# A change to a kernel

A Trainium2 kernel in raw Bass. Each change is traced through the code before it is run; then its result is given, and at the end why.

## The inputs

The reference program's inputs, by name, type and shape:

~~~text
x: float32 [3327, 256]
adj: int32 [3327, 3327]
L0_gnn_W: float32 [256, 256]
L0_gnn_r: float32 [512, 1]
L0_ffn_gate_w: float32 [256, 8]
L0_ffn_gate_b: float32 [8]
L0_ffn_W1: float32 [8, 256, 512]
L0_ffn_b1: float32 [8, 512]
L0_ffn_W2: float32 [8, 512, 256]
L0_ffn_b2: float32 [8, 256]
L1_gnn_weight: float32 [256, 256]
L1_gnn_weight_u: float32 [4, 64, 1]
L1_gnn_weight_v: float32 [4, 64, 1]
L1_gnn_bias: float32 [1, 256]
L1_gnn_proj_w: float32 [256, 256]
L1_gnn_proj_b: float32 [256]
L1_ffn_Wr: float32 [256, 8]
L1_ffn_br: float32 [8]
L1_ffn_ln_g: float32 [8, 256]
L1_ffn_ln_b: float32 [8, 256]
L1_ffn_W1: float32 [8, 256, 1024]
L1_ffn_b1: float32 [8, 1024]
L1_ffn_W2: float32 [8, 1024, 256]
L1_ffn_b2: float32 [8, 256]
~~~

## The kernel

This version passes the check below. Parts that the changes do not touch are left out, as marked.

~~~python
from contextlib import ExitStack
import concourse.bass as bass
from concourse import mybir
ALU = mybir.AluOpType
ACT = mybir.ActivationFunctionType
F32 = mybir.dt.float32
BF16 = mybir.dt.bfloat16
U8 = mybir.dt.uint8
I8 = mybir.dt.int8
U32 = mybir.dt.uint32
F8 = mybir.dt.float8e4
F8W = mybir.dt.float8e5
I32 = mybir.dt.int32
AXX = mybir.AxisListType.X
P = 128
NODES = 3327
T = 26
NP = T * P
D = 256
KC = D // P
VW = 260
E = 8
EPS = 1e-5
SLOPE = 0.2
PAIRS = T // 2
RUN_TILES = 2 * T + E - 1
SLOT_TILES = RUN_TILES
assert RUN_TILES % 4 == 3
MASK_AT = 0
MASK_WORDS = NP * T // 4
V_AT = MASK_AT + MASK_WORDS
WORK_AT = V_AT + T * VW
# ... lines 33 to 39 stand in the diff
    def __init__(self, heads, bins, width):
        self.H = heads
        self.HD = D // heads
        self.B = bins
        self.W = width
        self.NQ = 3 if heads > 1 else 2
        self.blocks = NP // width
        self.tail = NP - self.blocks * width
# ... lines 48 to 50 left out
def program(nc, x_in, adjT, w0T, w0, r0, w1, w1T, uv1, proj_wT, bias1, proj_b1,
# ... lines 52 to 54 left out
    with ctx:
        def sb(name, shape, dt=F32):
            return ctx.enter_context(nc.sbuf_tensor(name, shape, dt))
        def sem(name):
            held.append(nc.alloc_semaphore(name=name))
            return held[-1]
        held = []
        def hand_over():
            got, ones_ = list(held), list(start_at_one)
            held.clear()
            start_at_one.clear()
            return got, ones_
        bank = [ctx.enter_context(nc.psum_tensor(f"bank{i}", [P, 512], F32)) for i in range(8)]
        X = sb("X", [P, T * D])
        arena = sb("arena", [P, ARENA])
        def words(start, n):
            return arena[:, start:start + n]
        mask = words(MASK_AT, MASK_WORDS).bitcast(U8)
        V = words(V_AT, T * VW)
        ident = sb("ident", [P, P])
        zeros = sb("zeros", [P, 512], BF16)
        bin_no = sb("bin_no", [P, 64])
        stats = sb("stats", [P, T * 6])
        mv = sb("mv", [P, T * 3])
        rstd = sb("rstd", [P, T])
        s_all = sb("s_all", [P, 2 * 4 * T])
        reach = sb("reach", [P, 8])
        reach_all = sb("reach_all", [P, 8])
        bin_w = sb("bin_w", [P, 4])
        s_min = sb("s_min", [P, 4])
        top_add = sb("top_add", [P, 4])
        edges = sb("edges", [P, 128])
        found = sb("found", [P, 4 * T])
        m_row = sb("m_row", [P, 4 * T])
        q_cols = sb("q_cols", [P, 3 * 4 * T])
        d_all = sb("d_all", [P, 4 * T])
# ... lines 91 to 94 left out
        earlier = sb("earlier", [P, P], BF16)
# ... lines 96 to 98 left out
        ones_t = sb("ones_t", [P, T])
# ... lines 100 to 104 left out
        den = sb("den", [P, 16])
        rden = sb("rden", [P, 16])
# ... lines 107 to 113 stand in the diff
                             x_in[g * PAIRS * P:(g + 1) * PAIRS * P, :].rearrange("(t p) d -> p t d", p=P)
                             ).then_inc(x_loaded, 16)
        spare_clean = sem("spare_clean")
        xe_clean = sem("xe_clean")
        id_zero = sem("id_zero")
        tri_base = sem("tri_base")
        def constants_gpsimd(pool):
            pool.memset(ident[:, :], 0.0).then_inc(id_zero, 1)
# ... lines 122 to 138 left out
            pool.memset(ones_t[:, :], 1.0).then_inc(const_ready, 1)
            pool.iota(row_id[:, :], [[P, T]], base=1, channel_multiplier=1,
                      allow_small_or_imprecise_dtypes=True).then_inc(const_ready, 1)
# ... lines 142 to 164 stand in the diff
                H, B = L.H, L.B
                k = WORK_AT
                self.w_cols = H * L.HD + 2 * H
                self.wmat = words(k, KC * self.w_cols)
                k += KC * self.w_cols
                self.wT = words(k, KC * D)
# ... lines 171 to 190 stand in the diff
                k += 8
                self.best = words(k, 1)
                k += 1
                self.qt = words(k, L.NQ * P)
# ... lines 195 to 205 stand in the diff
                    self.live = [words(k + s * H * L.W // 4, H * L.W // 4).bitcast(U8) for s in range(2)]
                    k += 2 * H * L.W // 4
# ... lines 208 to 213 stand in the diff
                    self.exp_bank = [bank[4 + h] for h in range(4)]
# ... lines 215 to 219 left out
                self.stat = sem(tag + "stat")
# ... lines 221 to 226 left out
                self.reach_part = sem(tag + "reach_part")
# ... lines 228 to 242 left out
                self.bin_steps = sem(tag + "bin_steps")
# ... lines 244 to 249 stand in the diff
                self.exps = sem(tag + "exps")
                self.qt_ready = sem(tag + "qt_ready")
                self.qt_copied = sem(tag + "qt_copied")
                self.q_stored = sem(tag + "q_stored")
# ... lines 254 to 256 left out
                self.rows_loaded = [sem(f"{tag}rows_loaded{s}") for s in range(2)]
                self.rows_free = [sem(f"{tag}rows_free{s}") for s in range(2)]
                self.prob_ready = [sem(f"{tag}prob_ready{s}") for s in range(self.slots)]
# ... lines 260 to 268 left out
                self.out_ready = sem(tag + "out_ready")
                self.x_added = sem(tag + "x_added")
# ... lines 271 to 307 left out
            def values_vector(self, v):
# ... lines 309 to 324 left out
                def norm(i, s):
                    t = 2 * i + s
                    v.wait_ge(self.tp_ready[s], i + 1)
                    v.tensor_scalar(self.xn[s], X[:, at(t * D, D)], mv[:, at(t, 1)], rstd[:, at(t, 1)],
                                    ALU.subtract, ALU.mult).then_inc(self.xn_ready[s], 1)
                def keep(i, s):
# ... lines 331 to 333 left out
                    if H > 1:
                        v.tensor_copy(V[:, at(t * VW, VW)].rearrange("p (h n) -> p h n", n=65)[:, :, 0:64],
                                      vb[:, 0:D].rearrange("p (h n) -> p h n", n=64))
                        v.tensor_tensor(X[:, at(t * D, D)], X[:, at(t * D, D)], self.pbias[:, 0:D],
                                        ALU.add).then_inc(self.pb, 1)
                        v.wait_ge(self.pb, t + 2)
                        v.tensor_tensor(X[:, at(t * D, D)], bank[5 + s][:, 0:D], X[:, at(t * D, D)], ALU.add)
                    else:
                        v.tensor_copy(V[:, at(t * VW, D)], vb[:, 0:D])
                    v.tensor_copy(s_cols[:, at(t, 1), :], vb[:, D:D + 2 * H].rearrange("p (o q) -> p o q", o=1)
# ... lines 344 to 353 stand in the diff
                layer_norm_sqrt(a, self)
                with a.Fori(0, PAIRS) as i:
# ... lines 356 to 359 left out
            def values_tensor(self, pe):
                L, H = self.L, self.L.H
# ... lines 362 to 452 left out
            def own_row_tensor(self, pe):
                HT = self.L.H * T
# ... lines 455 to 457 left out
            def own_row_scalar(self, a):
                HT = self.L.H * T
                a.wait_ge(self.own_turned, 1)
                a.copy(self.own, bank[0][0:HT, 0:P]).then_inc(self.own_copied, 1)
            def own_row_sync(self, sp):
                HT = self.L.H * T
# ... lines 464 to 466 left out
            def reach_tensor(self, pe):
                H2 = 2 * self.L.H
                pe.wait_ge(self.reach_part, 2)
                pe.transpose(bank[7][0:H2, 0:P], reach[:, 0:H2], ident[:, :]).then_inc(self.reach_turned, 1)
# ... lines 471 to 474 left out
            def count_pairs(self, eng, body):
                with eng.Fori(0, PAIRS // 2) as g:
                    for half in range(2):
                        body(2 * g + half, g, half)
# ... lines 479 to 485 stand in the diff
                               ).then_inc(self.conv_a[s], 1)
# ... lines 487 to 493 stand in the diff
                                      mask[:, at((2 * pair + s) * NP + self.CA, NP - self.CA)]
                                      ).then_inc(self.conv_v[s], 1)
                self.count_pairs(v, body)
            def count_tensor(self, pe):
                H, B = self.L.H, self.L.B
                HB = H * B
                per = 512 // HB
                nb = -(-T // per)
                pe.wait_ge(self.edge_ready, H)
# ... lines 503 to 515 left out
            def rows_vector(self, v):
                L, H, B = self.L, self.L.H, self.L.B
                HB, HT = H * B, H * T
# ... lines 519 to 550 left out
            def rows_scalar(self, a):
                HT = self.L.H * T
                a.activation(d_all[:, 0:HT], s_all[:, 0:HT], ACT.Exp, scale=SLOPE)
                a.wait_ge(self.m_steps, 4)
                a.activation(q_cols[:, HT:2 * HT], q_cols[:, HT:2 * HT], ACT.Exp).then_inc(self.exps, 1)
            def rows_tensor(self, pe):
                HT = self.L.H * T
                pe.wait_ge(self.exps, 1)
                pe.wait_ge(self.cpos_done, 1)
                for q in range(2):
                    pe.transpose(bank[q][0:HT, 0:P], q_cols[:, q * HT:(q + 1) * HT], ident[:, :]
                                 ).then_inc(self.qt_ready, 1)
            def rows_sync(self, sp):
                HT = self.L.H * T
                sp.wait_ge(self.qt_copied, 2)
# ... lines 566 to 571 stand in the diff
                        body(2 * bp + r, bp, r, self.nt)
                body(self.L.blocks, self.L.blocks // 2, 0, self.L.tail // P)
            def attend_sync(self, sp):
                L = self.L
                q_all = qd[0:L.NQ * L.H * T, :].rearrange("(r t) p -> r (t p)", t=T)
                def body(b, bp, r, nt):
                    sp.wait_ge(self.rows_free[r], bp + 1)
                    w = nt * P
                    sp.dma_start(self.rows[r].rearrange("p (q w) -> p q w", w=L.W)[:, :, 0:w],
                                 q_all[:, at(b * L.W, w)].partition_broadcast(P)).then_inc(self.rows_loaded[r], 16)
                self.each_block(sp, body)
            def attend_scalar(self, a):
                L, H = self.L, self.L.H
                def body(b, bp, r, nt):
# ... lines 586 to 594 left out
            def attend_vector(self, v):
                L, H, W = self.L, self.L.H, self.L.W
# ... lines 597 to 643 left out
            def attend_tensor(self, pe):
                L, H, W = self.L, self.L.H, self.L.W
                cols = H * (L.HD + 1)
                def body(b, bp, r, nt):
# ... lines 648 to 650 left out
                    with pe.Fori(0, PAIRS) as i:
                        for s in range(2):
                            c = 2 * i + s
                            pe.wait_ge(self.prob_ready[s], b * PAIRS + i + 1)
                            for n in range(nt):
                                for h in range(H):
                                    hw = L.HD + 1
                                    last = pe.matmul(bank[n][:, h * hw:(h + 1) * hw],
                                                     self.prob[s][:, h * W + n * P:h * W + (n + 1) * P],
                                                     V[:, at(c * VW + h * hw, hw)],
# ... lines 661 to 698 stand in the diff
                    v.wait_ge(self.b_done, b + 1)
                    for n in range(nt):
# ... lines 701 to 760 stand in the diff
                    sp.dma_start(xd[at(i * 2 * P, 2 * P), :].rearrange("(t p) d -> p t d", p=P),
                                 X[:, at(i * 2 * D, 2 * D)].rearrange("p (t d) -> p t d", d=D)
                                 ).then_inc(self.x_kept, 16)
                sp.wait_ge(self.x_kept, 16 * PAIRS)
        class Signed:
            W = 512
            NT = W // P
            BLOCKS = NP // W
            STEP = 4
            STEPS = T // STEP
            HC = 65
            KW = 3 * HC
# ... lines 773 to 811 left out
            def each_block(self, eng, body):
                with eng.Fori(0, self.BLOCKS // 2) as j:
                    for r in range(2):
                        body(j, r, self.NT)
                body(self.BLOCKS // 2, 0, self.NT // 2)
# ... lines 817 to 820 left out
                    def body(j, r, nt):
                        sp.wait_ge(self.row_used[r], h * (4 - r) + j + 1)
                        sp.dma_start(self.row[r][:, 0:nt * P],
                                     flat[at(((2 * H + h) * T) * P + (2 * j + r) * self.W, nt * P)]
                                     .partition_broadcast(P)).then_inc(self.row_loaded[r], 16)
# ... lines 826 to 1047 left out
        class Experts:
# ... lines 1049 to 1145 left out
                self.stat = sem(tag + "stat")
# ... lines 1147 to 1153 left out
                self.exps = sem(tag + "exps")
# ... lines 1155 to 1182 left out
            def route_sync(self, sp, gate_w, gate_b, b1m, w2m, total, ln):
# ... lines 1184 to 1205 left out
                if self.second_norm:
                    sp.dma_start(self.b1, b1m).then_inc(self.b_loaded, 16)
# ... lines 1208 to 1214 stand in the diff
                    n[0] += 1
                    ins.then_inc(r, 1)
                    v.wait_ge(r, n[0])
                scale = rstd[:, :]
                if self.second_norm:
# ... lines 1220 to 1222 left out
                    v.tensor_scalar(self.scale_x, self.scale_x, EPS, None, ALU.add).then_inc(self.var_ready, 1)
                    v.wait_ge(self.sd_ready, 2)
                    step(v.reciprocal(self.scale_x, self.scale_x))
                    scale = self.scale_x
# ... lines 1227 to 1360 left out
            def route_tensor(self, pe):
# ... lines 1362 to 1369 left out
                def logits_of(i, s):
                    pe.wait_ge(self.xt_ready[s], i + 2)
                    for k in range(KC):
# ... lines 1373 to 1378 stand in the diff
                        turn(i + s, 1 - s)
# ... lines 1380 to 1520 left out
            def tiles_vector(self, v):
                v.wait_ge(self.b_loaded, 32)
                def tile(i, s):
# ... lines 1524 to 1528 left out
                    v.tensor_tensor(self.ysum[s], bank[5 + s][:, 0:D], self.b2[:, at(e * D, D)], ALU.add
                                    ).then_inc(self.ysum_ready, 1)
# ... lines 1531 to 1547 stand in the diff
        def layer_norm_stats(v, sems, nth=1, done=False):
            if not done:
                with v.Fori(0, 2) as half:
                    for q in range(PAIRS):
                        t = half * PAIRS + q
                        v.bn_stats(stats[:, at(t * 6, 6)], X[:, at(t * D, D)]).then_inc(sems.stat, 1)
            v.wait_ge(sems.stat, T * nth)
# ... lines 1555 to 1575 left out
        A0 = Attention(L0, "a0_")
        a0_sems, a0_ones = hand_over()
        def give_ones(eng, sems):
            for free in sems:
                eng.sem_inc(free, 1)
        with nc.Block() as block:
            @block.sync
            def _(sp):
                loads_sync(sp)
                give_ones(sp, a0_ones[0::2])
            @block.scalar
            def _(a):
                A0.values_sync(a)
            @block.tensor
            def _(pe):
                give_ones(pe, a0_ones[1::2])
# ... lines 1592 to 1650 stand in the diff
            with nc.Block() as block:
                @block.sync
                def _(sp):
                    X_.route_sync(sp, gate_w, gate_b, b1m, w2m, totals[0], ln)
                @block.gpsimd
                def _(pool):
                    X_.route_gpsimd(pool)
                @block.vector
                def _(v):
                    X_.route_vector(v)
                @block.scalar
                def _(a):
                    X_.route_scalar(a)
                @block.tensor
                def _(pe):
                    X_.route_tensor(pe)
            with nc.Block() as block:
                @block.sync
                def _(sp):
                    give_ones(sp, next_ones)
                    X_.tiles_sync(sp, w1m, b1m, b2m)
                @block.gpsimd
                def _(pool):
                    X_.tiles_gpsimd(pool, totals)
                @block.vector
                def _(v):
                    X_.tiles_vector(v)
                @block.scalar
                def _(a):
                    X_.tiles_scalar(a)
                @block.tensor
                def _(pe):
                    X_.tiles_tensor(pe)
# ... lines 1684 to 1693 left out
            def _(sp):
                A1.back_load(sp, 0)
                give_ones(sp, q1_ones)
                A1.own_row_sync(sp)
            @block.vector
            def _(v):
                A1.back_vector(v)
                A1.values_vector(v)
                A1.reach_vector(v)
                A1.far_vector(v)
            @block.scalar
            def _(a):
                A1.back_load(a, 1)
                A1.values_sync(a)
                A1.values_scalar(a)
                A1.own_row_scalar(a)
            @block.tensor
            def _(pe):
                A1.values_tensor(pe)
                A1.reach_tensor(pe)
                A1.own_row_tensor(pe)
# ... lines 1715 to 1720 left out
            def _(sp):
                with sp.If(sp.value_load(is_far[0:1, 0:1], min_val=0, max_val=1) > 0):
                    A1.rows_sync(sp)
                    A1.attend_sync(sp)
                with sp.Else():
                    Q1.row_sync(sp)
                give_ones(sp, x1_ones)
            @block.vector
            def _(v):
                with v.If(v.value_load(is_far[0:1, 0:1], min_val=0, max_val=1) > 0):
                    A1.bins_vector(v)
                    A1.count_vector(v)
                    A1.rows_vector(v)
                    A1.attend_vector(v)
                with v.Else():
                    Q1.split_vector(v)
            @block.scalar
            def _(a):
                with a.If(a.value_load(is_far[0:1, 0:1], min_val=0, max_val=1) > 0):
                    A1.count_scalar(a)
                    A1.rows_scalar(a)
                    A1.attend_scalar(a)
                with a.Else():
                    Q1.sign_scalar(a)
# ... lines 1745 to 1764 left out
    adjT = np.zeros((NP, NP), np.int32)
    adjT[:NODES, :NODES] = np.asarray(adj).T
    for n in range(NODES, NP):
        adjT[n, n] = 1
# ... lines 1769 to 1802 left out
    qd = nc.dram_tensor("qd", (3 * 4 * T, P), F32, kind="Internal").ap()
    xd = nc.dram_tensor("xd", (NP + P, D), F32, kind="Internal").ap()
    xe = nc.dram_tensor("xe", (NP + P, D), F32, kind="Internal").ap()
    xs = nc.dram_tensor("xs", (NP + P, D), F32, kind="Internal").ap()
# ... lines 1807 to 1809 left out
~~~

## The check

Each version is built for the chip and then run in the instruction-level simulator with its race detector on. The run must end, and the outputs must be finite and agree with the reference within bounds. A version can fail by a data race, a semaphore race, a deadlock, NaN or inf, wrong values, a read of memory that it has not written, or a refusal by the build. The simulator fills memory that was never written with NaN and refuses most reads of bytes that still belong to an earlier tile.

## Change 1, to the kernel above

~~~diff
--- before.py
+++ after.py
@@ -33,7 +33,11 @@
 ARENA = 44184
 QUICK_REACH = 60.0
 STEEP = 2.0 ** 100
-QUICK_SPAN = 75.0
+QUICK_SPAN = 10.0
+IDLE_PRODUCTS = 32
+IN_VALUES = 6
+SIDES = (0, 12, T)
+GROUPS = ((0, 12), (12, 21), (21, T))
 def at(start, size):
     return bass.ds(start, size)
 class Layer:
@@ -107,7 +111,7 @@
         start_at_one = []
         x_loaded = sem("x_loaded")
         const_ready = sem("const_ready")
-        mask_loaded = [sem("mask_loaded0"), sem("mask_loaded1")]
+        mask_loaded = [sem(f"mask_loaded{k}") for k in range(3)]
         def loads_sync(sp):
             for g in range(2):
                 sp.dma_start(X[:, g * PAIRS * D:(g + 1) * PAIRS * D].rearrange("p (t d) -> p t d", d=D),
@@ -142,23 +146,30 @@
             pool.iota(spare_row[:, :], [[1, 1]], base=NP + 1, channel_multiplier=1,
                       allow_small_or_imprecise_dtypes=True).then_inc(const_ready, 1)
         CONSTS = 10
+        mask_ready = sem("mask_ready")
         def mask_loads_gpsimd(pool, weights_loaded):
             pool.wait_ge(weights_loaded, 48)
             pool.wait_ge(x_loaded, 32)
-            def load(pair, slot):
-                for half in range(2):
-                    c = 2 * pair + half
-                    pool.dma_start(mask[:, at(c * NP, NP)].rearrange("p (a n) -> p a n", a=2),
-                                   adjT[at(c * P, P), :].rearrange("p (a n) -> p a n", a=2)
-                                   ).then_inc(mask_loaded[slot], 16)
-            load(0, 0)
-            load(1, 1)
-            with pool.Fori(0, PAIRS // 2 - 1) as g:
-                for slot in range(2):
-                    pool.wait_ge(mask_loaded[slot], 32 * g + 32)
-                    load(2 * g + 2 + slot, slot)
-            pool.wait_ge(mask_loaded[0], 32 * 6)
-            load(PAIRS - 1, 0)
+            m8 = mask.rearrange("p (c n) -> p c n", c=T)
+            def load(k):
+                side, c = k // PAIRS, 2 * (k % PAIRS)
+                a, b = SIDES[side] * P, SIDES[side + 1] * P
+                if k >= 3:
+                    pool.wait_ge(mask_loaded[k % 3], 16 * (k // 3))
+                pool.dma_start(m8[:, c:c + 2, a:b],
+                               adjT[c * P:(c + 2) * P, a:b].rearrange("(c p) n -> p c n", p=P)
+                               ).then_inc(mask_loaded[k % 3], 16)
+            for k in range(2 * PAIRS):
+                load(k)
+        def first_shift(v, k):
+            w = words(MASK_AT, MASK_WORDS).bitcast(U32).rearrange("p (c w) -> p c w", c=T)[
+                :, 2 * k:2 * k + 2, 0:SIDES[1] * P // 4]
+            v.wait_ge(mask_loaded[k % 3], 16 * (k // 3 + 1))
+            v.tensor_scalar(w, w, 3, None, ALU.logical_shift_left).then_inc(mask_ready, 1)
+        def second_shift(v, c):
+            w = words(MASK_AT, MASK_WORDS).bitcast(U32)[
+                :, at(c * (NP // 4) + SIDES[1] * P // 4, (T - SIDES[1]) * P // 4)]
+            v.tensor_scalar(w, w, 3, None, ALU.logical_shift_left).then_inc(mask_ready, 1)
         class Attention:
             def __init__(self, L, tag):
                 self.L, self.tag = L, tag
@@ -171,20 +182,23 @@
                 k += KC * D
                 self.attn_vec = words(k, KC * 2 * H)
                 k += KC * 2 * H
-                self.proj = words(k, KC * D)
-                k += KC * D
-                self.pbias = words(k, 2 * D)
-                k += 2 * D
+                if H > 1:
+                    self.proj = words(k, KC * D)
+                    k += KC * D
+                    self.pbias = words(k, 2 * D)
+                    k += 2 * D
                 self.xn = [words(k + s * D, D) for s in range(2)]
                 k += 2 * D
                 self.xt = [words(k + s * D, D) for s in range(2)]
                 k += 2 * D
-                self.conv = [words(k + s * NP // 2, NP // 2).bitcast(BF16) for s in range(2)]
-                k += NP
+                if H > 1:
+                    self.conv = [words(k + s * NP // 2, NP // 2).bitcast(BF16) for s in range(2)]
+                    k += NP
                 self.above = words(k, T * H * B // 2).bitcast(BF16)
                 k += T * H * B // 2
-                self.cpos = words(k, T * H * B)
-                k += T * H * B
+                n_cpos = T * H * B if H > 1 else 12 * B
+                self.cpos = words(k, n_cpos)
+                k += n_cpos
                 self.ones_row = words(k, P)
                 k += P
                 self.diag = words(k, 8)
@@ -195,11 +209,12 @@
                 self.own = words(k, P)[0:L.H * T, :]
                 k += L.NQ * P
                 assert k <= ARENA, (tag, k)
-                k = WORK_AT
+                if H > 1:
+                    k = WORK_AT
                 RW = L.NQ * H * L.W
                 self.rows = [words(k + r * RW, RW) for r in range(2)]
                 k += 2 * RW
-                self.slots = 2 if H > 1 else 4
+                self.slots = 2 if H > 1 else self.RING
                 self.prob = [words(k + s * H * L.W, H * L.W) for s in range(self.slots)]
                 k += self.slots * H * L.W
                 if H > 1:
@@ -208,6 +223,8 @@
                 else:
                     self.attn_out = words(k, T * D)
                     k += T * D
+                    self.exp_spare = words(k, 1)
+                    k += 1
                 assert k <= ARENA, (tag, k)
                 self.nt = L.W // P
                 if H > 1:
@@ -244,6 +261,7 @@
                 self.edge_ready = sem(tag + "edge_ready")
                 self.above_ready = sem(tag + "above_ready")
                 self.cpos_done = sem(tag + "cpos_done")
+                self.counted = sem(tag + "counted")
                 self.found_done = sem(tag + "found_done")
                 self.top_done = sem(tag + "top_done")
                 self.m_steps = sem(tag + "m_steps")
@@ -344,10 +362,16 @@
                                   ).then_inc(self.vp_free[s], 1)
                 for s in range(2):
                     norm(0, s)
-                with v.Fori(0, PAIRS - 1) as i:
+                alone = PAIRS - 1 if H > 1 else PAIRS - 1 - IN_VALUES
+                with v.Fori(0, alone) as i:
                     for s in range(2):
                         norm(i + 1, s)
                         keep(i, s)
+                for i in range(alone, PAIRS - 1):
+                    for s in range(2):
+                        norm(i + 1, s)
+                        keep(i, s)
+                    first_shift(v, i - alone)
                 for s in range(2):
                     keep(PAIRS - 1, s)
             def values_scalar(self, a):
@@ -479,7 +503,6 @@
                 body(PAIRS - 1, PAIRS // 2, 0)
             def count_scalar(self, a):
                 def body(pair, g, half):
-                    a.wait_ge(mask_loaded[half], 32 * (g + 1))
                     for s in range(2):
                         a.wait_ge(self.conv_used[s], pair + 1)
                         a.copy(self.conv[s][:, 0:self.CA], mask[:, at((2 * pair + s) * NP, self.CA)]
@@ -487,7 +510,6 @@
                 self.count_pairs(a, body)
             def count_vector(self, v):
                 def body(pair, g, half):
-                    v.wait_ge(mask_loaded[half], 32 * (g + 1))
                     for s in range(2):
                         v.wait_ge(self.conv_used[s], pair + 1)
                         v.tensor_copy(self.conv[s][:, self.CA:NP],
@@ -566,6 +588,110 @@
                 sp.dma_start(qd[0:2 * HT, :].rearrange("(q r) p -> r q p", r=HT),
                              self.qt[0:HT, 0:2 * P].rearrange("r (q p) -> r q p", p=P)).then_inc(self.q_stored, 16)
                 sp.wait_ge(self.q_stored, 16)
+            def group_columns(self, g):
+                t0, t1 = GROUPS[g]
+                if g == 0:
+                    return [bank[5 + (t - t0) // 8][:, at((t - t0) % 8 * 64, 64)] for t in range(t0, t1)]
+                return [bank[3 + (t - t0) // 3][:, at(D + 1 + (t - t0) % 3 * 64, 64)] for t in range(t0, t1)]
+            def group_count(self, pe, g, c):
+                t0 = GROUPS[g][0]
+                for n, col in enumerate(self.group_columns(g)):
+                    a = c * NP + (t0 + n) * P
+                    last = pe.matmul(col, mask.bitcast(F8)[:, a:a + P],
+                                     self.above[:, at(c * self.L.B, self.L.B)],
+                                     start=False, stop=False, skip_group_check=True)
+                return last
+            def first_count_tensor(self, pe):
+                pe.wait_ge(self.edge_ready, 1)
+                for b in (5, 6):
+                    pe.matmul(bank[b][:, :], zeros[:, 0:P], zeros[:, :], start=True, stop=True)
+                pe.wait_ge(self.above_ready, 1)
+                for c in range(T):
+                    if c % 2 == 0:
+                        pe.wait_ge(mask_ready, c // 2 + 1)
+                    last = self.group_count(pe, 0, c)
+                last.then_inc(self.counted, 1)
+                pe.wait_ge(self.exps, 1)
+                t0, t1 = GROUPS[0]
+                for q in range(2):
+                    pe.transpose(bank[7][0:t1 - t0, q * P:(q + 1) * P], q_cols[:, q * T + t0:q * T + t1], ident[:, :]
+                                 ).then_inc(self.qt_ready, 1)
+            def group_found(self, v, g):
+                t0, t1 = GROUPS[g]
+                n, B = t1 - t0, self.L.B
+                per = 8 if g == 0 else 3
+                first = 5 if g == 0 else 3
+                at_ = 0 if g == 0 else D + 1
+                for b in range(-(-n // per)):
+                    w = min(per, n - b * per) * B
+                    v.tensor_scalar(self.cpos[:, b * per * B:b * per * B + w], bank[first + b][:, at_:at_ + w], 0.0,
+                                    None, ALU.is_gt).then_inc(self.cpos_done, 1)
+            CPOS = (2, 5, 7)
+            def group_rows(self, v, g):
+                t0, t1 = GROUPS[g]
+                n, B = t1 - t0, self.L.B
+                v.wait_ge(self.cpos_done, self.CPOS[g])
+                f, m, si = found[:, t0:t1], m_row[:, t0:t1], s_all[:, T + t0:T + t1]
+                v.tensor_reduce(f, self.cpos[:, 0:n * B].rearrange("p (t b) -> p t b", b=B), AXX, ALU.add
+                                ).then_inc(self.found_done, 1)
+                v.wait_ge(self.found_done, g + 1)
+                v.tensor_scalar(m, f, bin_w[:, 0:1], top_add[:, 0:1], ALU.mult, ALU.add).then_inc(self.top_done, 1)
+                v.wait_ge(self.top_done, g + 1)
+                v.tensor_tensor(m, si, m, ALU.add).then_inc(self.m_steps, 1)
+                v.wait_ge(self.m_steps, 4 * g + 1)
+                v.scalar_tensor_tensor(out=f, in0=m, scalar=SLOPE, in1=m, op0=ALU.mult, op1=ALU.max
+                                       ).then_inc(self.m_steps, 1)
+                v.wait_ge(self.m_steps, 4 * g + 2)
+                v.tensor_tensor(q_cols[:, t0:t1], si, f, ALU.subtract).then_inc(self.m_steps, 1)
+                v.scalar_tensor_tensor(out=q_cols[:, T + t0:T + t1], in0=si, scalar=SLOPE, in1=f,
+                                       op0=ALU.mult, op1=ALU.subtract).then_inc(self.m_steps, 1)
+            def first_rows_vector(self, v):
+                for k in range(IN_VALUES, PAIRS):
+                    first_shift(v, k)
+                v.wait_ge(self.counted, 1)
+                self.group_found(v, 0)
+                self.group_rows(v, 0)
+                t0, t1 = GROUPS[0]
+                for q in range(2):
+                    v.wait_ge(self.qt_ready, q + 1)
+                    v.tensor_copy(self.qt[0:t1 - t0, q * P:(q + 1) * P], bank[7][0:t1 - t0, q * P:(q + 1) * P]
+                                  ).then_inc(self.qt_copied, 1)
+            def group_scalar(self, a, g):
+                t0, t1 = GROUPS[g]
+                a.wait_ge(self.m_steps, 4 * g + 4)
+                a.activation(q_cols[:, T + t0:T + t1], q_cols[:, T + t0:T + t1], ACT.Exp).then_inc(self.exps, 1)
+            def first_rows_scalar(self, a):
+                a.wait_ge(self.reach_part, 2)
+                a.activation(d_all[:, 0:T], s_all[:, 0:T], ACT.Exp, scale=SLOPE)
+                self.group_scalar(a, 0)
+            def group_sync(self, sp, g):
+                t0, t1 = GROUPS[g]
+                if g == 0:
+                    sp.wait_ge(self.qt_copied, 2)
+                    sp.dma_start(qd[0:2 * T, :].rearrange("(q r) p -> r q p", r=T)[t0:t1],
+                                 self.qt[0:t1 - t0, 0:2 * P].rearrange("r (q p) -> r q p", p=P)
+                                 ).then_inc(self.q_stored, 16)
+                    sp.wait_ge(self.q_stored, 16)
+                    return
+                sp.wait_ge(self.exps, g + 1)
+                for q in range(2):
+                    sp.dma_start(qd[q * T + t0:q * T + t1, :].rearrange("t p -> p t"),
+                                 q_cols[:, q * T + t0:q * T + t1], allow_slow_non_contiguous=True
+                                 ).then_inc(self.q_stored, 16)
+                sp.wait_ge(self.q_stored, 16 + 32 * g)
+            def single_sync(self, sp):
+                L = self.L
+                q_all = qd[0:2 * T, :].rearrange("(r t) p -> r (t p)", t=T)
+                self.group_sync(sp, 0)
+                for b in range(L.blocks + 1):
+                    r, w = b % 2, L.W if b < L.blocks else L.tail
+                    if b == 4:
+                        self.group_sync(sp, 1)
+                    if b == 7:
+                        self.group_sync(sp, 2)
+                    sp.wait_ge(self.rows_free[r], b // 2 + 1)
+                    sp.dma_start(self.rows[r].rearrange("p (q w) -> p q w", w=L.W)[:, :, 0:w],
+                                 q_all[:, b * L.W:b * L.W + w].partition_broadcast(P)).then_inc(self.rows_loaded[r], 16)
             def each_block(self, eng, body):
                 with eng.Fori(0, self.L.blocks // 2) as bp:
                     for r in range(2):
@@ -661,38 +787,72 @@
                                                      start=False, stop=False, skip_group_check=True)
                             last.then_inc(self.prob_used[s], 1)
                 self.each_block(pe, body)
+            RING = 8
             def each_chunk(self, eng, body):
-                with eng.Fori(0, T // 4) as i:
-                    for q in range(4):
-                        body(4 * i + q, q, i)
-                for q in range(T % 4):
-                    body(T // 4 * 4 + q, q, T // 4)
+                R = self.RING
+                with eng.Fori(0, T // R) as i:
+                    for q in range(R):
+                        body(R * i + q, q, i)
+                for q in range(T % R):
+                    body(T // R * R + q, q, T // R)
+            def ring_uses(self, q):
+                return T // self.RING + (q < T % self.RING)
+            def gelu_pairs(self, a, first, last):
+                for i in range(first, last):
+                    o = self.attn_out[:, i * 2 * D:(i + 1) * 2 * D]
+                    a.activation(o, o, ACT.Gelu).then_inc(self.out_ready, 1)
             def single_scalar(self, a):
-                def body(b, bp, r, nt):
-                    a.wait_ge(self.rows_loaded[r], 16 * (bp + 1))
+                def block_of(b, nt):
+                    r = b % 2
+                    a.wait_ge(self.rows_loaded[r], 16 * (b // 2 + 1))
                     def chunk(c, q, i):
-                        s, used = q % 2, b * PAIRS + 2 * i + q // 2
+                        s, used = q % 2, b * PAIRS + self.RING // 2 * i + q // 2
                         a.wait_ge(self.exp_used[s], used + 1)
                         a.activation(self.exp_bank[s][:, 0:nt * P], self.rows[r][:, 0:nt * P], ACT.Exp,
                                      bias=s_all[:, at(c, 1)]).then_inc(self.exp_ready[s], 1)
                     self.each_chunk(a, chunk)
-                self.each_block(a, body)
-            def single_vector(self, v):
-                L, W, nt_ = self.L, self.L.W, self.nt
-                def larger(b, r, nt, c, q, i):
-                    w, s, used = nt * P, q % 2, b * PAIRS + 2 * i + q // 2
-                    v.wait_ge(self.prob_used[q], b * (7 - q // 2) + i + 1)
+                def exp_again():
+                    a.activation(self.exp_spare, ones_t[:, 0:1], ACT.Exp)
+                for b in range(3):
+                    block_of(b, self.nt)
+                self.group_scalar(a, 1)
+                block_of(3, self.nt)
+                a.wait_ge(self.banks_free[0], 3)
+                self.gelu_pairs(a, 0, 4)
+                exp_again()
+                block_of(4, self.nt)
+                self.group_scalar(a, 2)
+                for b in range(5, 7):
+                    block_of(b, self.nt)
+                a.wait_ge(self.banks_free[1], 4)
+                self.gelu_pairs(a, 4, 9)
+                exp_again()
+                block_of(7, self.nt)
+                block_of(8, self.L.tail // P)
+                a.wait_ge(self.banks_free[1], 5)
+                self.gelu_pairs(a, 9, 12)
+                a.wait_ge(self.banks_free[0], 6)
+                self.gelu_pairs(a, 12, PAIRS)
+            def single_vector(self, v, stat):
+                L, W, nt_, R = self.L, self.L.W, self.nt, self.RING
+                assert L.blocks == 8 and T == 3 * R + 2
+                def larger(b, nt, c, q, i):
+                    w, r, s, used = nt * P, b % 2, q % 2, b * PAIRS + R // 2 * i + q // 2
+                    v.wait_ge(self.prob_used[q], b * self.ring_uses(q) + i + 1)
                     v.wait_ge(self.exp_ready[s], used + 1)
                     v.scalar_tensor_tensor(out=self.prob[q][:, 0:w], in0=self.rows[r][:, W:W + w],
                                            scalar=d_all[:, at(c, 1)], in1=self.exp_bank[s][:, 0:w],
                                            op0=ALU.mult, op1=ALU.max).then_inc(self.exp_used[s], 1)
                 def masked(b, nt, c, q, i):
-                    w, s, used = nt * P, q % 2, b * PAIRS + 2 * i + q // 2
+                    w, s, used = nt * P, q % 2, b * PAIRS + R // 2 * i + q // 2
                     v.wait_ge(self.exp_used[s], used + 2)
                     v.tensor_tensor(self.prob[q][:, 0:w], self.prob[q][:, 0:w], mask[:, at(c * NP + b * W, w)],
                                     ALU.min).then_inc(self.prob_ready[q], 1)
-                def normalise(b, bp, r, nt):
-                    v.wait_ge(self.acc_done[r], bp + 1)
+                def normalise(b, nt):
+                    r = b % 2
+                    v.wait_ge(self.acc_done[r], b // 2 + 1)
+                    if b in (1, 3):
+                        self.group_found(v, b // 2 + 1)
                     for n in range(nt):
                         last = v.reciprocal(rden[:, n:n + 1], bank[3 * r + n][:, D:D + 1])
                     last.then_inc(self.b_done, 1)
@@ -701,60 +861,92 @@
                         last = v.tensor_scalar(self.attn_out[:, at((b * nt_ + n) * D, D)], bank[3 * r + n][:, 0:D],
                                                rden[:, n:n + 1], None, ALU.mult)
                     last.then_inc(self.banks_free[r], 1)
-                def body(b, bp, r, nt, earlier_block=None):
-                    larger(b, r, nt, 0, 0, 0)
-                    for q in range(4):
-                        larger(b, r, nt, q + 1, (q + 1) % 4, (q + 1) // 4)
+                def add_pairs(first, last):
+                    for i in range(first, last):
+                        v.wait_ge(self.out_ready, i + 1)
+                        xs_ = X[:, i * 2 * D:(i + 1) * 2 * D]
+                        v.tensor_tensor(xs_, xs_, self.attn_out[:, i * 2 * D:(i + 1) * 2 * D], ALU.add
+                                        ).then_inc(self.x_added, 1)
+                def stats_of(first, last):
+                    for i in range(first, last):
+                        v.wait_ge(self.x_added, i + 1)
+                        for t in (2 * i, 2 * i + 1):
+                            v.bn_stats(stats[:, t * 6:t * 6 + 6], X[:, t * D:(t + 1) * D]).then_inc(stat, 1)
+                def block_of(b, nt):
+                    if b == 1:
+                        for k in range(3):
+                            v.wait_ge(mask_loaded[k], 16 * ((2 * PAIRS - 1 - k) // 3 + 1))
+                    larger(b, nt, 0, 0, 0)
+                    for q in range(R):
+                        larger(b, nt, q + 1, (q + 1) % R, (q + 1) // R)
                         masked(b, nt, q, q, 0)
-                    if earlier_block is not None:
-                        normalise(*earlier_block)
-                    with v.Fori(1, T // 4) as i:
-                        for q in range(4):
-                            larger(b, r, nt, 4 * i + q + 1, (q + 1) % 4, i + (q + 1) // 4)
-                            masked(b, nt, 4 * i + q, q, i)
-                    n = T // 4
-                    larger(b, r, nt, T - 1, 1, n)
+                        if b == 1:
+                            second_shift(v, q)
+                        if q == 3 and b > 0:
+                            normalise(b - 1, nt_)
+                    if b in (2, 4):
+                        self.group_rows(v, b // 2)
+                    if b == 5:
+                        add_pairs(0, 4)
+                    if b == 6:
+                        stats_of(0, 4)
+                    if b == 7:
+                        add_pairs(4, 7)
+                    if b == 8:
+                        stats_of(4, 7)
+                    n = T // R
+                    with v.Fori(1, n) as i:
+                        for q in range(R):
+                            larger(b, nt, R * i + q + 1, (q + 1) % R, i + (q + 1) // R)
+                            masked(b, nt, R * i + q, q, i)
+                            if b == 1:
+                                second_shift(v, R * i + q)
+                    larger(b, nt, T - 1, 1, n)
                     for q in range(2):
-                        masked(b, nt, 4 * n + q, q, n)
-                    v.wait_ge(self.prob_ready[1], (b + 1) * 7)
-                    v.sem_inc(self.rows_free[r], 1)
-                B = L.blocks
-                body(0, 0, 0, nt_)
-                with v.Fori(0, (B - 2) // 2) as j:
-                    body(2 * j + 1, j, 1, nt_, (2 * j, j, 0, nt_))
-                    body(2 * j + 2, j + 1, 0, nt_, (2 * j + 1, j, 1, nt_))
-                body(B - 1, B // 2 - 1, 1, nt_, (B - 2, B // 2 - 1, 0, nt_))
-                body(B, B // 2, 0, L.tail // P, (B - 1, B // 2 - 1, 1, nt_))
-                normalise(B, B // 2, 0, L.tail // P)
+                        masked(b, nt, R * n + q, q, n)
+                        if b == 1:
+                            second_shift(v, R * n + q)
+                    v.wait_ge(self.prob_ready[1], (b + 1) * self.ring_uses(1))
+                    v.sem_inc(self.rows_free[b % 2], 1)
+                for b in range(L.blocks):
+                    block_of(b, nt_)
+                block_of(L.blocks, L.tail // P)
+                add_pairs(7, 9)
+                stats_of(7, 9)
+                add_pairs(9, 12)
+                stats_of(9, 12)
+                normalise(L.blocks, L.tail // P)
+                add_pairs(12, PAIRS)
+                stats_of(12, PAIRS)
             def single_tensor(self, pe):
                 L = self.L
-                def body(b, bp, r, nt):
-                    pe.wait_ge(self.banks_free[r], bp + 1)
+                def block_of(b, nt):
+                    r = b % 2
+                    group = {1: 1, 3: 2}.get(b)
+                    pe.wait_ge(self.banks_free[r], b // 2 + 1)
+                    w = D + 1 if group is None else D + 1 + 3 * L.B
                     for n in range(nt):
-                        pe.matmul(bank[3 * r + n][:, 0:D + 1], zeros[:, 0:P], zeros[:, 0:D + 1], start=True,
-                                  stop=True)
+                        pe.matmul(bank[3 * r + n][:, 0:w], zeros[:, 0:P], zeros[:, 0:w], start=True, stop=True)
                     def chunk(c, q, i):
-                        pe.wait_ge(self.prob_ready[q], b * (7 - q // 2) + i + 1)
+                        pe.wait_ge(self.prob_ready[q], b * self.ring_uses(q) + i + 1)
                         for n in range(nt):
                             last = pe.matmul(bank[3 * r + n][:, 0:D + 1], self.prob[q][:, n * P:(n + 1) * P],
                                              V[:, at(c * VW, D + 1)], start=False, stop=False,
                                              skip_group_check=True)
                         last.then_inc(self.prob_used[q], 1)
-                    self.each_chunk(pe, chunk)
+                        if group is not None:
+                            pe.wait_ge(mask_ready, PAIRS + c + 1)
+                            self.group_count(pe, group, c)
+                    if group is None:
+                        self.each_chunk(pe, chunk)
+                    else:
+                        for c in range(T):
+                            chunk(c, c % self.RING, c // self.RING)
                     pe.matmul(bank[3 * r][:, 0:64], zeros[:, 0:P], zeros[:, 0:64], start=False, stop=False,
                               skip_group_check=True).then_inc(self.acc_done[r], 1)
-                self.each_block(pe, body)
-            def gelu_scalar(self, a):
-                a.wait_ge(self.banks_free[0], self.L.blocks // 2 + 1 + 1)
-                for i in range(PAIRS):
-                    o = self.attn_out[:, i * 2 * D:(i + 1) * 2 * D]
-                    a.activation(o, o, ACT.Gelu).then_inc(self.out_ready, 1)
-            def gelu_vector(self, v):
-                with v.Fori(0, PAIRS) as i:
-                    v.wait_ge(self.out_ready, i + 1)
-                    xs = X[:, at(i * 2 * D, 2 * D)]
-                    v.tensor_tensor(xs, xs, self.attn_out[:, at(i * 2 * D, 2 * D)], ALU.add
-                                    ).then_inc(self.x_added, 1)
+                for b in range(L.blocks):
+                    block_of(b, self.nt)
+                block_of(L.blocks, L.tail // P)
             def gelu_sync(self, sp):
                 with sp.Fori(0, PAIRS) as i:
                     sp.wait_ge(self.x_added, i + 1)
@@ -1208,7 +1400,7 @@
                     sp.wait_ge(self.x_spilled, 16)
                     sp.wait_ge(self.lng_loaded, 32)
             def route_vector(self, v):
-                layer_norm_stats(v, self)
+                layer_norm_stats(v, self, done=not self.second_norm)
                 r = self.route
                 n = [0]
                 def step(ins):
@@ -1373,6 +1565,11 @@
                         last = pe.matmul(bank[2][:, at((2 * i + s) * E, E)], self.xt[s][:, k * P:(k + 1) * P],
                                          self.gate[:, k * E:(k + 1) * E], start=(k == 0), stop=(k == KC - 1))
                     last.then_inc(self.lg_done, 1)
+                    idle_product()
+                def idle_product():
+                    pe.matmul(bank[6][:, :], zeros[:, 0:P], zeros[:, :], start=True, stop=True)
+                with pe.Fori(0, IDLE_PRODUCTS):
+                    idle_product()
                 turn(0, 0)
                 with pe.Fori(0, PAIRS - 1) as i:
                     for s in range(2):
@@ -1531,17 +1728,9 @@
                     v.wait_ge(self.ysum_ready, g + 1)
                     v.tensor_scalar(self.ry[s], self.ysum[s], slot_w[:, at(g, 1)], None, ALU.mult
                                     ).then_inc(self.ry_ready[s], 1)
-                slices = 26
-                size = MASK_WORDS // slices
                 for s in range(2):
                     tile(0, s)
-                with v.Fori(1, slices + 1) as i:
-                    if not self.second_norm:
-                        m32 = words(MASK_AT, MASK_WORDS).bitcast(U32)[:, at((i - 1) * size, size)]
-                        v.tensor_scalar(m32, m32, 3, None, ALU.logical_shift_left)
-                    for s in range(2):
-                        tile(i, s)
-                with v.Fori(slices + 1, RUN_TILES // 2) as i:
+                with v.Fori(1, RUN_TILES // 2) as i:
                     for s in range(2):
                         tile(i, s)
                 tile(RUN_TILES // 2, 0)
@@ -1592,59 +1781,42 @@
             @block.gpsimd
             def _(pool):
                 constants_gpsimd(pool)
+        X0 = Experts(512, "x0_", V_AT, 38016, False)
+        x0_sems, x0_ones = hand_over()
         with nc.Block() as block:
             @block.sync
             def _(sp):
-                A0.rows_sync(sp)
+                give_ones(sp, x0_ones)
+                for t in (xs, xd, out):
+                    sp.dma_start(t[NP:NP + P, :], zeros[:, :].bitcast(F32)).then_inc(spare_clean, 16)
+                A0.single_sync(sp)
+                A0.gelu_sync(sp)
+                sp.wait_ge(spare_clean, 48)
             @block.gpsimd
             def _(pool):
                 mask_loads_gpsimd(pool, A0.w_loaded)
+                pool.dma_start(xe.rearrange("(t p) d -> p t d", p=P),
+                               zeros[:, :].bitcast(F32).rearrange("p (o d) -> p o d", o=1).to_broadcast([P, T + 1, D])
+                               ).then_inc(xe_clean, 16)
+                pool.wait_ge(xe_clean, 16)
             @block.vector
             def _(v):
                 v.wait_ge(x_loaded, 32)
                 A0.values_vector(v)
                 A0.reach_vector(v)
                 A0.bins_vector(v)
-                A0.count_vector(v)
-                A0.rows_vector(v)
+                A0.first_rows_vector(v)
+                A0.single_vector(v, X0.stat)
             @block.scalar
             def _(a):
                 A0.values_scalar(a)
-                A0.count_scalar(a)
-                A0.rows_scalar(a)
+                A0.first_rows_scalar(a)
+                A0.single_scalar(a)
             @block.tensor
             def _(pe):
                 A0.values_tensor(pe)
                 A0.reach_tensor(pe)
-                A0.count_tensor(pe)
-                A0.rows_tensor(pe)
-        X0 = Experts(512, "x0_", V_AT, 38016, False)
-        x0_sems, x0_ones = hand_over()
-        with nc.Block() as block:
-            @block.sync
-            def _(sp):
-                A0.attend_sync(sp)
-                give_ones(sp, x0_ones)
-                for t in (xs, xd, out):
-                    sp.dma_start(t[NP:NP + P, :], zeros[:, :].bitcast(F32)).then_inc(spare_clean, 16)
-                A0.gelu_sync(sp)
-                sp.wait_ge(spare_clean, 48)
-            @block.gpsimd
-            def _(pool):
-                pool.dma_start(xe.rearrange("(t p) d -> p t d", p=P),
-                               zeros[:, :].bitcast(F32).rearrange("p (o d) -> p o d", o=1).to_broadcast([P, T + 1, D])
-                               ).then_inc(xe_clean, 16)
-                pool.wait_ge(xe_clean, 16)
-            @block.vector
-            def _(v):
-                A0.single_vector(v)
-                A0.gelu_vector(v)
-            @block.scalar
-            def _(a):
-                A0.single_scalar(a)
-                A0.gelu_scalar(a)
-            @block.tensor
-            def _(pe):
+                A0.first_count_tensor(pe)
                 A0.single_tensor(pe)
         nc.clear_and_free_semaphores(a0_sems)
         def experts_blocks(X_, totals, next_ones, gate_w, gate_b, w1m, b1m, w2m, b2m, ln=None):
~~~

### Trace

1. The diff, hunk by hunk.
 - Constants: `QUICK_SPAN` 75 to 10; `SIDES`, `GROUPS`, `IN_VALUES=6`, `IDLE_PRODUCTS`.
 - Mask loads: 26 DMAs on three semaphores; `first_shift`/`second_shift` shift the mask in place and raise `mask_ready`.
 - Arena: `proj`, `pbias`, `conv` only for H>1; `cpos` 12*B; single-head rows no longer overlay `WORK_AT`; `exp_spare`.
 - `values_vector`: six shifts woven in. `count_*`: mask waits removed.
 - New group methods: counts in banks 5, 6 (group 0) and in 3..5 at column 257 (groups 1, 2); transposes in bank 7; `qd` stored by groups.
 - `single_*`: ring of 8, unrolled blocks, interleaved Gelu, add and stats.
 - Route: stats done earlier for X0; idle products on bank 6. Tiles: old shift removed. Two blocks merged into one.

2. Space for A0, in words. W: `L.blocks == 8` and 3-tile blocks give W=384, tail 256. `WORK_AT` = 21632+6760 = 28392. Then wmat 516, wT 512, attn_vec 4, xn 512, xt 512, above 832, cpos 768, ones 128, diag 8, best 1, qt 256: 32441. Rows 1536, prob 8*384=3072, attn_out 6656, spare 1: 43706, under 44184 by 1912 bytes. Rows and probabilities no longer overlay live `above`/`cpos`, which groups 1 and 2 still need.

3. Mask loads. Load k waits `16 * (k // 3)` on its own semaphore, so one DMA is in flight per semaphore and each full count is exact. `first_shift(k)` needs `16 * (k // 3 + 1)`. At block 1 the vector waits 144, 144, 128; loads 0,3..24 and 1,4..25 are nine each, 2..23 eight. These match.

4. Shift once each? First half: k=0..5 in values, 6..12 in `first_rows_vector`, words 0..383 of each chunk. Second half: c=0..25 in block 1, 448 words from 384. Each byte is shifted once, replacing the removed shift in tiles. A byte becomes 8, whose positive fp8 value in the group counts only feeds `is_gt 0`; as u8 the minimum is against 8 where it was 1. The upper-bound row should hold probabilities near or below 1, so that minimum still passes edges.

5. Can `masked` read a shift on its own engine too early? PE waits `mask_ready` up to 13 before raising `counted`, and the vector waits `counted`: that closes the first half. In block 1 PE waits 14+c, up to 39, before `acc_done[1]`; the vector takes that in `normalise(1)`, before block 4 reads columns from 1536. Closed.

6. Ring counts. `ring_uses` is 4 for q=0,1 and 3 otherwise. Chunk 8 takes slot 0, i=1; chunk 24 slot 0, i=3; chunk 25 slot 1, i=3. Exp uses per parity are 13 per block, `4*i + q//2`; chunk 25 gives 12. `masked` waits `used + 2`, covering the initial one. These agree on all three engines.

7. Groups 1 and 2. Blocks 1 and 3 zero 257+192=449 columns of banks 3..5 before counting. Nine and five tiles use three and two banks. `CPOS` 2, 5, 7 equals the increments; `m_steps` ends at 4, 8, 12. `qd` groups cover blocks 0..3, 4..6, 7..8, matching the stores before b=4 and b=7.

8. Deadlock? ACT after block 2 waits 8 of `m_steps`; the vector raises them in block 2 after `normalise(1)`, with all exps for block 2 already ordered ahead of that wait. After block 4, 12 come in vector block 4. `banks_free[0]` 3 comes from normalise 0 and 2, reached in block 3; `banks_free[1]` 4 in block 6, 5 in block 8. Final `banks_free[0]` 6 comes from normalise(8), placed before the last adds. `out_ready` 4, 7, 9, 12, 13 precede each add. No cycle appears.

9. Stats: pairs 0..12 give 26 increments of `X0.stat`, what `layer_norm_stats(..., done=True)` waits for; each follows its `x_added`. Closed.

10. Group 0 PSUM. Banks 5 and 6 are zeroed after `edge_ready`, read after `counted`; block 1's reuse of bank 5 follows the probabilities of block 0, which follow `group_found(0)`. Exp use of PSUM waits for the stored rows. Closed.

11. The transposes of group 0. PE issues q=0 into `bank[7][0:12, 0:128]` and q=1 into `bank[7][0:12, 128:256]` back to back, each `.then_inc(self.qt_ready, 1)`. The vector loop does `v.wait_ge(self.qt_ready, q + 1)` and copies. At q=0 it waits for 1 only, then reads bank 7, partitions 0..11, while nothing orders PE's second transpose into the same bank and quadrant before or after that read. Is it closed by disjoint columns? The Trainium skill's PSUM page says TensorE write against a VectorE read of one bank and quadrant collides even at disjoint columns. The replaced `rows_tensor` wrote `bank[q]`, two banks, so the same count was enough there. Not closed: the pair is unordered on every run, because no wait holds PE back after q=0.

12. Remaining places. Idle products write bank 6 in the route block; the banks that `turn` uses are left out, so nothing is claimed. The increments of `above_ready` are also left out. `exp_spare` is written by ACT alone. The two group-store DMAs share `q_stored`, but only the full 48 and 80 are awaited.

13. Weighing: the counts, shifts, space and chains of steps 2 to 10 hold. One fault stands: step 11, an unordered PE write and vector read in one bank and quadrant, met before the first attention block. Whether the detector sees bank conflicts at disjoint columns is the remaining doubt. The forecast is a failure by a PSUM bank conflict on bank 7.

Verdict before the run: it fails with a data race (chance of passing: 36 in 100).

### Result

The version failed with a data race.

~~~text
PsumBankConflict: PSUM bank conflict (core 0): DVE READ(bank7) and the earlier PE WRITE(bank7) both use PSUM bank 7, partitions 0-31, and nothing orders them: the earlier instruction is PE instruction #426 and engine DVE is only synchronized with PE instructions through #425.
Prior Instruction I-3989 :  PE Matmult out=[dt.float32@bank7_set+128:[[512, 12], [1, 128]]] in=[dt.float32@ident_set:[[128, 128], [1, 128]], dt.float32@q_cols_set+26:[[312, 128], [1, 12]]] start_tensor_calc=True stop_tensor_calc=True is_transpose=True tile_size=(128, 32) tile_position=(0, 0)  update:S[a0_qt_ready]++1
Current Instruction I-689 : DVE TensorCopy wait:S[a0_qt_ready]>=1 out=[dt.float32@arena_set+32185:[[44184, 12], [1, 128]]] in=[dt.float32@bank7_set:[[512, 12], [1, 128]]]  update:S[a0_qt_copied]++1
~~~

## Trying a fix

Step 11 found it. The PE WRITE is #426, the transpose reading `q_cols_set+26` into `bank7_set+128`; the DVE READ is the q=0 copy with `S[a0_qt_ready]>=1`, synchronized only through #425. The first copy must wait for both transposes.

~~~diff
--- before.py
+++ after.py
@@ -654,5 +654,5 @@
                 t0, t1 = GROUPS[0]
                 for q in range(2):
-                    v.wait_ge(self.qt_ready, q + 1)
+                    v.wait_ge(self.qt_ready, 2)
                     v.tensor_copy(self.qt[0:t1 - t0, q * P:(q + 1) * P], bank[7][0:t1 - t0, q * P:(q + 1) * P]
                                   ).then_inc(self.qt_copied, 1)
~~~

With the count at 2, both PE writes to bank 7 are complete before either DVE copy starts. PE raises `qt_ready` twice without waiting for a copy in between, so the new wait adds no cycle. The columns, `qt_copied` and the arena stay as they were. The remaining risk is a second fault behind this one, in the route block's idle products on bank 6 or in left-out lines, whose bank users are not all printed. Chance of passing: 77 in 100.

The patched version passed the check.

The run confirms that waiting for 2 cures the fault: both PE writes finish before a copy reads bank 7. It gives up the overlap of the first copy with the second transpose. "The first copy must wait for both transposes" is too strong: writing the two transposes to two banks, as before the change, would also be enough with the old count, provided that nothing else uses the second bank at that time. The patched version was not run on a chip. No other printed place shows the slip.

## Why change 1 failed

The rule that decides the case comes from the Trainium skill's PSUM page: accesses by two engines must be ordered per bank and 32-partition quadrant, disjoint columns included. Before the change, `rows_tensor` wrote `bank[q]`, so a copy of the first transpose shared no bank with the second. The old copies and their waits are in left-out lines.

A chip is exposed too: the PSUM page measured a TensorE write beside a VectorE read raising `PSUM_COLLISION`, with mostly wrong data for the reader. How often these short accesses would overlap in time was not measured.

The trace in hindsight. The trace's forecast was right, and step 11 decided it. The message's `arena_set+32185` also confirms step 2's sum as far as `qt`, since 32441 less the 256 words of `qt` is 32185. The doubt in step 13, whether the checker objects at disjoint columns, is settled: the write is at columns 128 to 255, the read at 0 to 127. Step 11's "the same count was enough there" rests on left-out lines, since the old copies' waits are not printed. Step 4's "near or below 1" is a guess, which the pass of the patched version does not prove by itself. No second fault showed.

To carry over. When results that sat in two PSUM banks are packed into one, recheck every staged semaphore wait: a reader released by the first TensorE write can share bank and quadrant with the next write, even at disjoint columns.
